# A change to a kernel

A Trainium2 kernel in raw Bass. Each change is traced through the code before it is run; then its result is given, and at the end why.

## The inputs

From the reference program:

~~~python
kernel_name = 'mk_adj_ffn_d1_adj_512_6ccd2b'
~~~

The reference program's inputs, by name, type and shape:

~~~text
x: float32 [3327, 512]
adj: float32 [3327, 3327]
L0_gnn_w: float32 [512, 512]
L0_ffn_gw1: float32 [512, 256]
L0_ffn_gb1: float32 [256]
L0_ffn_gw2: float32 [256, 8]
L0_ffn_gb2: float32 [8]
L0_ffn_we1: float32 [8, 512, 1024]
L0_ffn_be1: float32 [8, 1024]
L0_ffn_we2: float32 [8, 1024, 512]
L0_ffn_be2: float32 [8, 512]
~~~

## The kernel

This version passes the check below. Parts that the changes do not touch are left out, as marked.

~~~python
import concourse.bass as bass
from concourse import mybir
from contextlib import ExitStack
F32 = mybir.dt.float32
F32R = mybir.dt.float32r
BF16 = mybir.dt.bfloat16
I32 = mybir.dt.int32
U32 = mybir.dt.uint32
ALU = mybir.AluOpType
ACT = mybir.ActivationFunctionType
AX = mybir.AxisListType
P = 128
N_TOK = 3327
NT = -(-N_TOK // P)
NP = NT * P
D = 512
DC = D // P
GH = 256
GC = GH // P
E = 8
# ... lines 21 to 29 left out
ROWS = NP + S_ROWS
SLOTS = (E + 1) * CAP
CW = 512
CT = CW // P
NCH = -(-NP // CW)
RING = 4
def build(nc, x, adj, adj_t, w, gw1, gb1, gw2, gb2, we1, be1, we2, be2, out):
    ctx = ExitStack()
    with ctx:
        arena = [-(-nc.sbuf_base // 32) * 32]
        def at(name, shape, dt):
            n = 1
            for k in shape[1:]:
                n *= k
            size = -(-n * (2 if dt == BF16 else 4) // 32) * 32
            t = nc.alloc_sbuf_tensor_at(name, shape, dt, offset=arena[0])
            arena[0] += size
            return t
        def sem(name):
            return ctx.enter_context(nc.semaphore(name))
        ident = at("ident", [P, P], F32)
# ... lines 51 to 53 left out
        ln_add = at("ln_add", [P, 2], F32)
# ... lines 55 to 57 left out
        tok_id = at("tok_id", [P, NT], I32)
        base0 = at("base0", [P, E], F32)
        base = at("base", [P, E], F32)
        common_end = arena[0]
        xs_hi = at("xs_hi", [P, NT, D], F32R)
        xs_lo = at("xs_lo", [P, NT, D], F32R)
        xs_end = arena[0]
        a_raw = at("a_raw", [P, RING, CW], F32)
# ... lines 66 to 85 stand in the diff
        mv2 = at("mv2", [P, 2, 2], F32)
        pk2 = at("pk2", [P, 2, 1], F32)
        rstd2 = at("rstd2", [P, 2, 1], F32)
# ... lines 89 to 114 left out
        past = at("past", [P, STEPS, E], F32)
        past_t = at("past_t", [P, STEPS, E], F32)
# ... lines 117 to 138 stand in the diff
        arena[0] = common_end
        w1_raw = at("w1_raw", [P, DC, H], F32)
        w2_raw = at("w2_raw", [P, HC, D], F32)
        w1_hi = at("w1_hi", [P, DC, H], F32R)
        w1_lo = at("w1_lo", [P, DC, H], F32R)
        w2_hi = at("w2_hi", [P, HC, D], F32R)
        w2_lo = at("w2_lo", [P, HC, D], F32R)
        x_g = at("x_g", [P, SJ, D], F32)
# ... lines 147 to 150 left out
        y_sb = at("y_sb", [P, SJ, D], F32)
        be1_sb = at("be1_sb", [P, HC], F32)
        be2_sb = at("be2_sb", [P, D], F32)
        list_g = at("list_g", [P, SJ, 2], I32)
        list_y = at("list_y", [P, SJ, 2], I32)
# ... lines 156 to 161 stand in the diff
        const_ld = sem("const_ld")
# ... lines 163 to 169 stand in the diff
        mv_done = sem("mv_done")
        scl_done = sem("scl_done")
        xn_done = sem("xn_done")
        xs_hi_done = sem("xs_hi_done")
        xs_lo_done = sem("xs_lo_done")
# ... lines 175 to 182 stand in the diff
        mt_ready = sem("mt_ready")
        mt_hi_done = sem("mt_hi_done")
        mt_lo_done = sem("mt_lo_done")
        y_ready = sem("y_ready")
        neg_done = sem("neg_done")
        exp_done = sem("exp_done")
        x1_done = sem("x1_done")
        mv2_done = sem("mv2_done")
        rstd2_done = sem("rstd2_done")
        xl_done = sem("xl_done")
        x1_st = [sem(f"x1_st{i}") for i in range(2)]
        xln_st = [sem(f"xln_st{i}") for i in range(2)]
# ... lines 195 to 231 left out
        ye_ready = sem("ye_ready")
        yb_done = sem("yb_done")
# ... lines 234 to 259 stand in the diff
            for p in range(N_PAIR):
                for name, fn in stages:
                    found.setdefault(pair_at[p] + STAGE[name] + shift, []).append((fn, p))
            return found
        def run(found, u):
            for fn, p in found.pop(u, ()):
                fn(p)
# ... lines 267 to 286 stand in the diff
                        sp.wait_ge(xn_done, NT - 1 + q)
# ... lines 288 to 312 stand in the diff
            finish(post)
            sp.wait_ge(phase1, 2)
            def step_loads(s, first):
                row = sp.value_load(sched[0:1, s, 0:1], min_val=0, max_val=SLOTS - S_ROWS)
                ex = sp.value_load(sched[0:1, s, 1:2], min_val=0, max_val=E - 1)
                if not first:
                    sp.wait_ge(xg_ld, 32 * s)
                sp.dma_start(list_g[:, :, :], lists[bass.ds(row, S_ROWS), :]
                             .rearrange("(p j) c -> p j c", p=P)).then_inc(lg_ld, 16)
                for m in range(4):
                    if not first:
                        sp.wait_ge(w1_lo_done, 4 * (s - 1) + m + 1)
# ... lines 325 to 327 left out
                if not first:
                    sp.wait_ge(gelu_done, HC * s)
                sp.dma_start(be1_sb[:, :], be1[bass.ds(ex, 1), :, :]
                             .rearrange("o p n -> (o p) n")).then_inc(be1_ld, 16)
                for m in range(4):
                    if not first:
                        sp.wait_ge(w2_lo_done, 4 * (s - 1) + m + 1)
# ... lines 335 to 341 left out
        def _(pool):
            own = [0]
            def link(ins):
                own[0] += 1
                ins.then_inc(pool_own, 1)
                pool.wait_ge(pool_own, own[0])
            pool.memset(ident[:, :], 0.0).then_inc(pool_own, 1)
            pool.memset(ones[:, :], 1.0).then_inc(pool_own, 1)
            pool.memset(ones_bf[:, :], 1.0).then_inc(pool_own, 1)
            pool.memset(ln_add[:, 0:1], EPS).then_inc(pool_own, 1)
            pool.memset(ln_add[:, 1:2], 1.0).then_inc(pool_own, 1)
# ... lines 353 to 366 left out
            link(pool.iota(tok_id[:, :], [[P, NT]], base=0, channel_multiplier=1))
            link(pool.iota(pre[:, :, 0], [[1, PRE]], base=0, channel_multiplier=PRE))
            pool.nop().then_inc(consts, 1)
            pool.dma_start(xln[NP:ROWS, :].rearrange("(j p) n -> p j n", p=P), zrow[:, :, :]).then_inc(pre_st, 16)
            pool.dma_start(out[NP:ROWS, :].rearrange("(j p) n -> p j n", p=P), zrow[:, :, :]).then_inc(pre_st, 16)
            pool.wait_ge(pre_rdy, 1)
            pool.dma_start(lists.rearrange("(p c) k -> p c k", p=P), pre[:, :, :]).then_inc(pre_st, 16)
# ... lines 374 to 400 stand in the diff
                pool.wait_ge(route_done, p + 1)
                if p == 0:
# ... lines 403 to 408 left out
                            in_=pay[:, p % 2, q, k, :], in_offset=None).then_inc(list_st, 16)
            for j in range(NT):
# ... lines 411 to 424 stand in the diff
                pool.wait_ge(xln_st[q], 16 * N_PAIR)
            pool.nop().then_inc(phase1, 1)
# ... lines 427 to 434 left out
            def gather(s, first):
                pool.wait_ge(lg_ld, 16 * s + 16)
                if not first:
                    pool.wait_ge(xe_ready, SJ * s)
                pool.sem_inc(waited, 1)
                for jj in range(SJ):
                    pool.indirect_dma_start(
                        out=x_g[:, jj, :], out_offset=None, in_=xln[:, :],
                        in_offset=bass.IndirectOffsetOnAxis(
                            ap=list_g[:, jj, 0:1].bitcast(U32), axis=0)).then_inc(xg_ld, 16)
            def add_rows(s):
                for jj in range(SJ):
                    pool.wait_ge(yw_done, SJ * s + jj + 1)
                    pool.sem_inc(waited, 1)
                    pool.indirect_dma_start(
                        out=out[:, :], out_offset=bass.IndirectOffsetOnAxis(
# ... lines 451 to 476 stand in the diff
                    act.activation(xt_hi[:, :, q * P:(q + 1) * P],
                                   bank[BY + q][:, :].rearrange("p (c n) -> p c n", c=DC),
# ... lines 479 to 484 stand in the diff
            def exp_logits(p):
                act.wait_ge(lc_done, p + 1)
# ... lines 487 to 518 stand in the diff
                act.wait_ge(w1_ld[m], 16 * s + 16)
                if not first:
                    act.wait_ge(h_ready, HC * (s - 1) + 2 * m + 2)
                act.activation(w1_hi[:, :, m * 256:(m + 1) * 256], w1_raw[:, :, m * 256:(m + 1) * 256],
                               ACT.Copy).then_inc(w1_hi_done, 1)
            def w2_split(s, m, first):
# ... lines 525 to 530 left out
                act.activation(w2_hi[:, 2 * m:2 * m + 2, :], w2_raw[:, 2 * m:2 * m + 2, :],
                               ACT.Copy).then_inc(w2_hi_done, 1)
            def xe_split(s):
                for jj in range(SJ):
                    act.wait_ge(xe_ready, SJ * s + jj + 1)
                    act.activation(xe_hi[:, :, jj * P:(jj + 1) * P],
                                   bank[jj][:, :].rearrange("p (c n) -> p c n", c=DC),
                                   ACT.Copy).then_inc(xe_hi_done, 1)
            def step(s, nxt):
                act.wait_ge(be1_ld, 16 * s + 16)
                for m in range(4):
# ... lines 542 to 547 left out
                    act.activation(h_hi[:, 2 * m:2 * m + 2, :], hb[:, :].rearrange("p (k n) -> p k n", k=2),
                                   ACT.Copy).then_inc(h_hi_done, 1)
# ... lines 550 to 565 left out
        def _(dve):
            own = [0]
            def link(ins):
                own[0] += 1
                ins.then_inc(dve_own, 1)
                dve.wait_ge(dve_own, own[0])
            dve.wait_ge(consts, 1)
            link(dve.tensor_scalar(pre[:, :, 0], pre[:, :, 0], S_ROWS - 1, None, ALU.bitwise_and))
            link(dve.tensor_scalar(pre[:, :, 0], pre[:, :, 0], float(DUMMY), None, ALU.add))
# ... lines 575 to 581 stand in the diff
                dve.bn_aggr(mv[:, j, :], stat6[:, j % 2, :]).then_inc(mv_done, 1)
            def xs_make(j):
                dve.wait_ge(scl_done, j + 1)
                dve.wait_ge(mv_done, j + 1)
                if j >= 2:
                    dve.wait_ge(xs_lo_done, j - 1)
                dve.tensor_scalar(x_n[:, j % 2, :], x_in[:, j % 2, :], mv[:, j, 0:1], scl[:, j:j + 1],
                                  ALU.subtract, ALU.mult).then_inc(xn_done, 1)
            def xs_rest(j):
# ... lines 591 to 636 stand in the diff
                    dve.tensor_tensor(xt_lo[:, :, q * P:(q + 1) * P],
                                      bank[BY + q][:, :].rearrange("p (c n) -> p c n", c=DC),
                                      xt_hi[:, :, q * P:(q + 1) * P].bitcast(F32),
# ... lines 640 to 645 stand in the diff
                dve.tensor_tensor(lc[:, :, :], lg[:, :, :], lmax[:, :].unsqueeze(2).to_broadcast([P, 2, E]),
                                  ALU.subtract).then_inc(lc_done, 1)
                dve.wait_ge(le_done, p + 1)
                link(dve.tensor_reduce(lsum[:, :], le[:, :, :], AX.X, ALU.add))
                link(dve.reciprocal(lrec[:, :], lsum[:, :]))
                link(dve.tensor_tensor(prob[:, :, :], le[:, :, :], lrec[:, :].unsqueeze(2).to_broadcast([P, 2, E]),
                                       ALU.mult))
                for q in range(2):
                    link(dve.max(top[:, q, :], prob[:, q, :]))
                dve.tensor_tensor(pd[:, :], top[:, :, 1], top[:, :, 0], ALU.subtract).then_inc(pd_done, 1)
# ... lines 656 to 661 left out
                dve.tensor_tensor(mask[:, :, :], hot[:, :, 0, :], hot[:, :, 1, :], ALU.add).then_inc(mask_done, 1)
# ... lines 663 to 666 left out
            def slots(p):
# ... lines 668 to 671 left out
                link(dve.tensor_tensor(pick[:, :, :, :], hot[:, :, :, :],
                                       rb[:, :, :].unsqueeze(2).to_broadcast([P, 2, TOP_K, E]), ALU.mult))
                link(dve.tensor_reduce(slotf[:, :, :], pick[:, :, :, :], AX.X, ALU.add))
# ... lines 675 to 677 left out
                link(dve.tensor_copy(pay[:, b, :, :, 0],
                                     tok_id[:, 2 * p:2 * p + 2].unsqueeze(2).to_broadcast([P, 2, TOP_K])))
# ... lines 680 to 715 stand in the diff
            link(dve.tensor_scalar(tiles_i[:, :], tiles_i[:, :], S_ROWS.bit_length() - 1, None,
                                   ALU.logical_shift_right))
            link(dve.tensor_copy(tiles_f[:, :], tiles_i[:, :]))
            link(dve.tensor_copy(cum[:, 0, :], tiles_f[:, :]))
            for n, d in enumerate((1, 2, 4)):
                link(dve.tensor_copy(cum[:, n + 1, 0:d], cum[:, n, 0:d]))
                link(dve.tensor_tensor(cum[:, n + 1, d:E], cum[:, n, d:E], cum[:, n, 0:E - d], ALU.add))
# ... lines 723 to 735 left out
            def w1_rest(s, m):
                dve.wait_ge(w1_hi_done, 4 * s + m + 1)
                dve.tensor_tensor(w1_lo[:, :, m * 256:(m + 1) * 256], w1_raw[:, :, m * 256:(m + 1) * 256],
                                  w1_hi[:, :, m * 256:(m + 1) * 256].bitcast(F32),
                                  ALU.subtract).then_inc(w1_lo_done, 1)
            def w2_rest(s, m):
                dve.wait_ge(w2_hi_done, 4 * s + m + 1)
                dve.tensor_tensor(w2_lo[:, 2 * m:2 * m + 2, :], w2_raw[:, 2 * m:2 * m + 2, :],
                                  w2_hi[:, 2 * m:2 * m + 2, :].bitcast(F32),
                                  ALU.subtract).then_inc(w2_lo_done, 1)
            def xe_rest(s):
                for jj in range(SJ):
                    dve.wait_ge(xe_hi_done, SJ * s + jj + 1)
                    dve.tensor_tensor(xe_lo[:, :, jj * P:(jj + 1) * P],
                                      bank[jj][:, :].rearrange("p (c n) -> p c n", c=DC),
                                      xe_hi[:, :, jj * P:(jj + 1) * P].bitcast(F32),
                                      ALU.subtract).then_inc(xe_lo_done, 1)
            def weigh(s, first):
                dve.wait_ge(be2_ld, 16 * s + 16)
                dve.wait_ge(ly_ld, 16 * s + 16)
                for jj in range(SJ):
                    dve.wait_ge(ye_ready, SJ * s + jj + 1)
                    if not first:
                        dve.wait_ge(y_add, 16 * (SJ * (s - 1) + jj + 1))
                    dve.tensor_tensor(y_sb[:, jj, :], bank[6 + jj][:, :], be2_sb[:, :], ALU.add).then_inc(yb_done, 1)
                    dve.wait_ge(yb_done, SJ * s + jj + 1)
                    dve.tensor_scalar(y_sb[:, jj, :], y_sb[:, jj, :], list_y[:, jj, 1:2].bitcast(F32), None,
                                      ALU.mult).then_inc(yw_done, 1)
            def step(s, nxt, earlier):
                for m in range(4):
                    dve.wait_ge(h_hi_done, 4 * s + m + 1)
                    dve.tensor_tensor(h_lo[:, 2 * m:2 * m + 2, :], bank[2 + m][:, :].rearrange("p (k n) -> p k n", k=2),
                                      h_hi[:, 2 * m:2 * m + 2, :].bitcast(F32), ALU.subtract).then_inc(h_lo_done, 1)
# ... lines 769 to 788 left out
        def _(pe):
            def three(dst, a_h, a_l, b_h, b_l, start, stop):
                pe.matmul(dst, a_h, b_h, start=start, stop=False)
                pe.matmul(dst, a_h, b_l, start=False, stop=False)
                return pe.matmul(dst, a_l, b_h, start=False, stop=stop)
# ... lines 794 to 815 stand in the diff
                for q in range(2):
                    pe.wait_ge(xl_done, 2 * p + q + 1)
                    for d in range(DC):
                        last = pe.transpose(bank[BY + q][:, d * P:(d + 1) * P], x_n[:, q, d * P:(d + 1) * P],
                                            ident[:, :])
                    last.then_inc(xt_ready, 1)
            def gate(p):
                pe.wait_ge(xt_lo_done, 2 * p + 2)
                if p > 0:
                    pe.wait_ge(g_done, GC * p)
                for hb in range(GC):
                    for d in range(DC):
                        last = three(bank[BG][:, hb * 256:(hb + 1) * 256],
                                     gw1_hi[:, d, hb * P:(hb + 1) * P], gw1_lo[:, d, hb * P:(hb + 1) * P],
                                     xt_hi[:, d, :], xt_lo[:, d, :], d == 0, d == DC - 1)
# ... lines 831 to 836 stand in the diff
                    for hb in range(GC):
                        last = pe.matmul(bank[BS][:, L_AT + q * E:L_AT + (q + 1) * E], g_t[:, hb, q * P:(q + 1) * P],
                                         gw2_sb[:, hb, :], start=hb == 0, stop=hb == GC - 1)
                last.then_inc(l_ready, 1)
            def ranks(p):
                pe.wait_ge(mask_done, p + 1)
                r = bank[BS]
# ... lines 844 to 848 left out
                          stop=True).then_inc(r_ready, 1)
# ... lines 850 to 869 stand in the diff
            pe.wait_ge(phase1, 2)
            def transpose_xe(s, first):
                if not first:
                    pe.wait_ge(xe_lo_done, SJ * s)
                for jj in range(SJ):
                    pe.wait_ge(xg_ld, 16 * (SJ * s + SJ))
                    for d in range(DC):
                        last = pe.transpose(bank[jj][:, d * P:(d + 1) * P], x_g[:, jj, d * P:(d + 1) * P],
                                            ident[:, :])
                    last.then_inc(xe_ready, 1)
            def step(s, nxt, first):
                pe.wait_ge(xe_lo_done, SJ * s + SJ)
                for k in range(HC):
# ... lines 883 to 886 left out
                    for d in range(DC):
                        last = three(bank[2 + k // 2][:, k % 2 * 256:k % 2 * 256 + 256],
                                     w1_hi[:, d, k * P:(k + 1) * P], w1_lo[:, d, k * P:(k + 1) * P],
                                     xe_hi[:, d, :], xe_lo[:, d, :], d == 0, d == DC - 1)
                    last.then_inc(h_ready, 1)
# ... lines 892 to 895 left out
                for k in range(HC):
# ... lines 897 to 899 left out
                    for jj in range(SJ):
                        last = three(bank[6 + jj][:, :], h_hi[:, k, jj * P:(jj + 1) * P], h_lo[:, k, jj * P:(jj + 1) * P],
                                     w2_hi[:, k, :], w2_lo[:, k, :], k == 0, k == HC - 1)
                        if k == HC - 1:
                            last.then_inc(ye_ready, 1)
                        elif k % 2 and jj == SJ - 1:
                            last.then_inc(w2_used, 1)
# ... lines 907 to 911 left out
def kernel(x, adj, L0_gnn_w, L0_ffn_gw1, L0_ffn_gb1, L0_ffn_gw2, L0_ffn_gb2, L0_ffn_we1, L0_ffn_be1,
# ... lines 913 to 936 left out
    args = [nc.dram_tensor(n, a.shape, mb.dt.from_np(a.dtype), kind="ExternalInput").ap() for n, a in arrays.items()]
    args.append(nc.dram_tensor("out_rows", (ROWS, D), F32, kind="ExternalOutput").ap())
# ... lines 939 to 941 left out
~~~

## The check

Each version is built for the chip and then run in the instruction-level simulator with its race detector on. The run must end, and the outputs must be finite and agree with the reference within bounds. A version can fail by a data race, a semaphore race, a deadlock, NaN or inf, wrong values, a read of memory that it has not written, or a refusal by the build. The simulator fills memory that was never written with NaN and refuses most reads of bytes that still belong to an earlier tile.

## Change 1, to the kernel above

~~~diff
--- before.py
+++ after.py
@@ -66,20 +66,18 @@
         a_hi = at("a_hi", [P, RING, CW], F32R)
         a_lo = at("a_lo", [P, RING, CW], F32R)
         m_at = arena[0]
-        m_raw = at("m_raw", [P, 2, CT, D], F32)
-        mt_at = arena[0]
-        mt_hi = at("mt_hi", [P, 2, DC, P], F32R)
-        mt_lo = at("mt_lo", [P, 2, DC, P], F32R)
+        m_raw = at("m_raw", [P, 3, CT, D], F32)
+        mt_hi = at("mt_hi", [P, DC, P], F32R)
+        mt_lo = at("mt_lo", [P, DC, P], F32R)
         x_in = at("x_in", [P, 2, D], F32)
         x_n = at("x_n", [P, 2, D], F32)
-        e_at = arena[0]
-        e_buf = at("e_buf", [P, 2, D], F32)
         stat6 = at("stat6", [P, 2, 6], F32)
         mv = at("mv", [P, NT, 2], F32)
         pk = at("pk", [P, 2, 2], F32)
         rs = at("rs", [P, NT, 2], F32)
         scl = at("scl", [P, NT], F32)
-        deg = at("deg", [P, NT], F32)
+        deg = at("deg", [P, NT, 2], F32)
+        deg1 = at("deg1", [P, 2, 1], F32)
         gb1_sb = at("gb1_sb", [P, GC], F32)
         gw2_sb = at("gw2_sb", [P, GC, E], F32)
         gb2_sb = at("gb2_sb", [P, E], F32)
@@ -117,22 +115,26 @@
         s_e = at("s_e", [P, STEPS], F32)
         s_t = at("s_t", [P, STEPS], F32)
         s_r = at("s_r", [P, STEPS, 2], F32)
-        rows_at = arena[0]
-        row_in = at("row_in", [P, 2, NP], F32)
-        rows_end = arena[0]
-        arena[0] = rows_at
-        w_hi = at("w_hi", [P, DC, D], F32R)
-        w_lo = at("w_lo", [P, DC, D], F32R)
-        gw1_hi = at("gw1_hi", [P, DC, GH], F32R)
-        xt_hi = at("xt_hi", [P, DC, 2 * P], F32R)
-        g_t = at("g_t", [P, GC, 2 * P], F32)
-        arena[0] = max(arena[0], rows_end)
-        gw1_lo = at("gw1_lo", [P, DC, GH], F32R)
-        xt_lo = at("xt_lo", [P, DC, 2 * P], F32R)
+        HALF = NP // 2
+        shared = arena[0]
+        row_in = at("row_in", [P, 3, HALF], F32)
+        m_late = at("m_late", [P, CT, D], F32)
+        late_end = arena[0]
         def over(name, shape, dt, place):
             return nc.alloc_sbuf_tensor_at(name, shape, dt, offset=place)
-        w_raw = over("w_raw", [P, DC, D], F32, mt_at)
-        gw1_raw = over("gw1_raw", [P, DC, GH], F32, e_at)
+        arena[0] = shared
+        w_raw = over("w_raw", [P, DC, D], F32, arena[0])
+        w_lo = at("w_lo", [P, DC, D], F32R)
+        gw1_raw = over("gw1_raw", [P, DC, GH], F32, arena[0])
+        gw1_lo = at("gw1_lo", [P, DC, GH], F32R)
+        w_hi = at("w_hi", [P, DC, D], F32R)
+        assert arena[0] <= shared + 3 * HALF * 4 + 512
+        arena[0] = max(arena[0], shared + 3 * HALF * 4)
+        xt_hi = at("xt_hi", [P, DC, 2 * P], F32R)
+        xt_lo = at("xt_lo", [P, DC, 2 * P], F32R)
+        arena[0] = max(arena[0], late_end)
+        gw1_hi = at("gw1_hi", [P, DC, GH], F32R)
+        g_t = at("g_t", [P, GC, 2 * P], F32)
         PRE = SLOTS // P
         pre = over("pre", [P, PRE, 2], I32, m_at)
         zrow = over("zrow", [P, SJ, D], F32, m_at + CT * D * 4)
@@ -156,6 +158,7 @@
         bank = [ctx.enter_context(nc.psum_tensor(f"bank{b}", [P, 512], F32)) for b in range(8)]
         BY, BG, BS = 4, 6, 7
         L_AT, R_AT, C_AT = 0, 32, 64
+        m_dram = nc.dram_tensor("m_dram", (P, CT, D), F32).ap()
         xln = nc.dram_tensor("xln", (ROWS, D), F32).ap()
         lists = nc.dram_tensor("lists", (SLOTS, 2), I32).ap()
         consts = sem("consts")
@@ -163,7 +166,7 @@
         w_ld = sem("w_ld")
         a_ld = [sem(f"a_ld{i}") for i in range(RING)]
         x_ld = [sem(f"x_ld{i}") for i in range(2)]
-        row_ld = [sem(f"row_ld{i}") for i in range(2)]
+        row_ld = [sem(f"row_ld{i}") for i in range(3)]
         pre_st = sem("pre_st")
         pre_rdy = sem("pre_rdy")
         deg_done = sem("deg_done")
@@ -175,8 +178,10 @@
         a_hi_done = sem("a_hi_done")
         a_lo_done = sem("a_lo_done")
         unit_done = sem("unit_done")
-        m_ready = sem("m_ready")
-        m_evac = sem("m_evac")
+        bank_full = sem("bank_full")
+        bank_read = sem("bank_read")
+        late_st = sem("late_st")
+        late_ld = sem("late_ld")
         m_full = sem("m_full")
         w_hi_done = sem("w_hi_done")
         w_lo_done = sem("w_lo_done")
@@ -234,26 +239,41 @@
         yw_done = sem("yw_done")
         y_add = sem("y_add")
         waited = sem("waited")
-        units = [(0, j, c) for j in range(NT) for c in range(2)]
-        for g in range(1, NCH - 1):
-            units += [(g, j, g + 1) for j in range(NT)]
+        LATE = 3
+        M_AT = {0: 0, 1: 1, 2: 2, LATE: 1, 4: 0, 5: 2, 6: 0}
+        turns = [((2, 3), 0, 3), ((0, 1), 0, 6), ((2, 3), 3, 9), ((0, 1), 6, 12), ((2, 3), 9, 15),
+                 ((0, 1), 12, 18), ((2, 3), 15, 21), ((0, 1), 18, NT), ((2, 3), 21, NT)]
+        units = []
+        for cs, j0, j1 in turns:
+            units += [(0, j, c, j == j0, j == j1 - 1) for j in range(j0, j1) for c in cs]
+        for g in range(1, NCH - 3):
+            units += [(g, j, g + 3, j == 0, j == NT - 1) for j in range(NT)]
         NU = len(units)
-        first_unit = {}
-        for u, (g, j, c) in enumerate(units):
-            first_unit.setdefault(g, u)
-        NG = NCH - 1
         N_PAIR = NT // 2
+        FIRST = next(u for u, v in enumerate(units) if v[0] == 1)
         def chunk_tiles(c):
             return min(CT, NT - c * CT)
-        pair_at, todo = {}, {1: [0, 1, 2, 3]}
-        for g in range(2, NG):
-            todo[g] = [2 * g, 2 * g + 1]
-        for g, pairs in todo.items():
-            for n, p in enumerate(pairs):
-                pair_at[p] = first_unit[g] + 1 + n * (5 if g == 1 else 12)
-        LAST = N_PAIR - 1
-        pair_at[LAST] = NU + 8
-        STAGE = {"mt": 1, "y0": 2, "y1": 3, "xt": 5, "gate": 6, "logit": 7, "rank": 8}
+        def bank_no(g, c, i):
+            return (c % 2 * CT if g == 0 else 0) + i
+        full = [(u, v[2], i) for u, v in enumerate(units) if v[4] for i in range(chunk_tiles(v[2]))]
+        number = {(u, i): n + 1 for n, (u, c, i) in enumerate(full)}
+        def before_bank(u, b):
+            ns = [n + 1 for n, (v, c, i) in enumerate(full) if v < u and bank_no(units[v][0], c, i) == b]
+            return ns[-1] if ns else 0
+        last_turn = {c: u for u, c, i in full}
+        first_turn = {}
+        for u, c, i in full:
+            first_turn.setdefault(c, u)
+        need = {}
+        for u, v in enumerate(units):
+            need.setdefault(v[1], u)
+        row_at = {}
+        for j in range(NT):
+            row_at.setdefault(max(0, min(4 * (j - 2), need[j] - 2)), []).append(j)
+        pair_at = {p: FIRST + 1 + 7 * p for p in range(N_PAIR)}
+        pair_at[N_PAIR - 1] += 3
+        STAGE = {"mt": 0, "y0": 1, "elu0": 2, "y1": 3, "elu1": 4, "norm1": 5, "xt": 6, "gate": 7,
+                 "logit": 8, "rank": 9}
         REACT = RING
         def events(stages, shift):
             found = {}
@@ -267,20 +287,32 @@
         def finish(found):
             for u in sorted(found):
                 run(found, u)
-        def bank_of(g, c, i):
-            return bank[(c * CT if g == 0 else 0) + i]
         def dinv(t):
             return rs[:, t, 1:2]
         def wait_unit(eng, u):
-            if units[u][1] == NT - 1:
-                eng.wait_ge(m_ready, min((units[u][2] + 1) * CT, NT))
+            if units[u][4]:
+                eng.wait_ge(bank_full, number[u, chunk_tiles(units[u][2]) - 1])
             else:
-                eng.wait_ge(unit_done, sum(1 for v in units[:u + 1] if v[1] < NT - 1))
+                eng.wait_ge(unit_done, sum(1 for v in units[:u + 1] if not v[4]))
+        def m_tile(t):
+            return m_raw[:, M_AT[t // CT], t % CT, :]
         block = ctx.enter_context(nc.Block())
         @block.sync
         def _(sp):
-            def load_x(t, q, n):
-                sp.dma_start(x_in[:, q, :], x[t * P:(t + 1) * P, :]).then_inc(x_ld[q], 16)
+            def load_rows(j):
+                if j >= 2:
+                    sp.wait_ge(xn_done, j - 1)
+                sp.dma_start(x_in[:, j % 2, :], x[j * P:(j + 1) * P, :]).then_inc(x_ld[j % 2], 16)
+                for h in range(2):
+                    n = 2 * j + h
+                    if n >= 3:
+                        sp.wait_ge(deg_done, n - 2)
+                    sp.dma_start(row_in[:, n % 3, :], adj[j * P:(j + 1) * P, h * HALF:(h + 1) * HALF])\
+                      .then_inc(row_ld[n % 3], 16)
+            def load_weights():
+                sp.wait_ge(deg_done, 2 * NT)
+                sp.dma_start(w_raw[:, :, :], w.rearrange("(c p) n -> p c n", p=P)).then_inc(w_ld, 16)
+                sp.dma_start(gw1_raw[:, :, :], gw1.rearrange("(c p) n -> p c n", p=P)).then_inc(w_ld, 16)
             def load_pair_x(p):
                 for q in range(2):
                     if p == 0:
@@ -288,25 +320,28 @@
                     else:
                         sp.wait_ge(x1_st[q], 16 * p)
                         sp.wait_ge(xl_done, 2 * p - 1 + q)
-                    load_x(2 * p + q, q, p)
-            post = events([("y0", load_pair_x)], 2)
-            for u, (g, j, c) in enumerate(units):
+                    t = 2 * p + q
+                    sp.dma_start(x_in[:, q, :], x[t * P:(t + 1) * P, :]).then_inc(x_ld[q], 16)
+            def load_late():
+                sp.wait_ge(late_st, 16)
+                sp.wait_ge(x1_done, 2 * CT)
+                sp.dma_start(m_raw[:, M_AT[LATE], :, :], m_dram).then_inc(late_ld, 16)
+            post = events([("y0", load_pair_x)], 4)
+            post.setdefault(pair_at[3] + 12, []).append((lambda p: load_late(), None))
+            post.setdefault(need[NT - 1] + 8, []).append((lambda p: load_weights(), None))
+            for u, (g, j, c, first, last) in enumerate(units):
                 run(post, u)
-                if g == 0 and c == 0:
-                    if j >= 2:
-                        sp.wait_ge(xn_done, j - 1)
-                    load_x(j, j % 2, j)
-                    if j >= 2:
-                        sp.wait_ge(deg_done, j - 1)
-                    sp.dma_start(row_in[:, j % 2, :], adj[j * P:(j + 1) * P, :]).then_inc(row_ld[j % 2], 16)
+                if u == 0:
+                    load_rows(0)
+                for jj in row_at.get(u, ()):
+                    if jj + 1 < NT:
+                        load_rows(jj + 1)
                 if u >= RING:
                     sp.wait_ge(a_lo_done, u - RING + 1)
                 n = chunk_tiles(c) * P
                 sp.dma_start(a_raw[:, u % RING, 0:n],
                              adj_t[j * P:(j + 1) * P, c * CW:c * CW + n]).then_inc(a_ld[u % RING], 16)
                 if u == 3:
-                    sp.dma_start(w_raw[:, :, :], w.rearrange("(c p) n -> p c n", p=P)).then_inc(w_ld, 16)
-                    sp.dma_start(gw1_raw[:, :, :], gw1.rearrange("(c p) n -> p c n", p=P)).then_inc(w_ld, 16)
                     sp.dma_start(gw2_sb[:, :, :], gw2.rearrange("(c p) n -> p c n", p=P)).then_inc(const_ld, 16)
                     sp.dma_start(gb1_sb[:, :], gb1).then_inc(const_ld, 16)
                     sp.dma_start(gb2_sb[:, :], gb2.partition_broadcast(P)).then_inc(const_ld, 16)
@@ -374,27 +409,30 @@
             def norm_scale(j):
                 k = j % 2
                 pool.wait_ge(mv_done, j + 1)
-                pool.wait_ge(deg_done, j + 1)
+                pool.wait_ge(deg_done, 2 * j + 2)
                 link(pool.tensor_tensor(pk[:, k, 0:1], mv[:, j, 1:2], ln_add[:, 0:1], ALU.add))
-                link(pool.tensor_tensor(pk[:, k, 1:2], deg[:, j:j + 1], ln_add[:, 1:2], ALU.add))
+                link(pool.tensor_tensor(deg1[:, k, :], deg[:, j, 0:1], deg[:, j, 1:2], ALU.add))
+                link(pool.tensor_tensor(pk[:, k, 1:2], deg1[:, k, :], ln_add[:, 1:2], ALU.add))
                 link(pool.tensor_tensor(rs[:, j, :], pk[:, k, :], ln_pow[:, :], ALU.pow))
                 pool.tensor_tensor(scl[:, j:j + 1], rs[:, j, 0:1], rs[:, j, 1:2], ALU.mult).then_inc(scl_done, 1)
             def add_self(c):
                 for i in range(chunk_tiles(c)):
                     t = c * CT + i
-                    pool.wait_ge(m_evac, t + 1)
-                    pool.tensor_tensor(m_raw[:, c % 2, i, :], m_raw[:, c % 2, i, :],
-                                       xs_lo[:, t, :].bitcast(F32), ALU.add).then_inc(m_full, 1)
-            def norm2(p):
-                for q in range(2):
-                    t = 2 * p + q
+                    m = m_late[:, i, :] if c == LATE else m_tile(t)
+                    pool.wait_ge(bank_read, number[last_turn[c], i])
+                    link(pool.tensor_tensor(m, m, xs_hi[:, t, :].bitcast(F32), ALU.add))
+                    pool.tensor_tensor(m, m, xs_lo[:, t, :].bitcast(F32), ALU.add).then_inc(m_full, 1)
+                if c == LATE:
+                    pool.wait_ge(m_full, (LATE + 1) * CT)
+                    pool.dma_start(m_dram, m_late[:, :, :]).then_inc(late_st, 16)
+            def norm2(p, q):
+                for t in (2 * p + q,):
                     pool.wait_ge(mv2_done, t + 1)
                     link(pool.tensor_tensor(pk2[:, q, :], mv2[:, q, 1:2], ln_add[:, 0:1], ALU.add))
                     pool.tensor_tensor(rstd2[:, q, :], pk2[:, q, :], ln_pow[:, 0:1], ALU.pow).then_inc(rstd2_done, 1)
                     pool.dma_start(out[t * P:(t + 1) * P, :], x_in[:, q, :]).then_inc(x1_st[q], 16)
-            def store_rows(p):
-                for q in range(2):
-                    t = 2 * p + q
+            def store_rows(p, q):
+                for t in (2 * p + q,):
                     pool.wait_ge(xl_done, t + 1)
                     pool.dma_start(xln[t * P:(t + 1) * P, :], x_n[:, q, :]).then_inc(xln_st[q], 16)
             def scatter_lists(p):
@@ -411,14 +449,15 @@
                 norm_scale(j)
             work = []
             for c in range(NCH):
-                g = max(c - 1, 0)
-                work.append((first_unit.get(g + 1, NU), 0, add_self, c))
+                work.append((last_turn[c] + REACT, 0, add_self, (c,)))
             for p in range(N_PAIR):
-                work.append((pair_at[p] + STAGE["y1"], 1, norm2, p))
-                work.append((pair_at[p] + STAGE["xt"], 2, store_rows, p))
-                work.append((pair_at[p] + STAGE["rank"], 3, scatter_lists, p))
-            for _, _, fn, n in sorted(work, key=lambda v: v[:2]):
-                fn(n)
+                work.append((pair_at[p] + STAGE["elu0"] + REACT, 1, norm2, (p, 0)))
+                work.append((pair_at[p] + STAGE["y1"] + REACT, 2, store_rows, (p, 0)))
+                work.append((pair_at[p] + STAGE["elu1"] + REACT, 1, norm2, (p, 1)))
+                work.append((pair_at[p] + STAGE["norm1"] + REACT, 2, store_rows, (p, 1)))
+                work.append((pair_at[p] + STAGE["rank"] + REACT, 3, scatter_lists, (p,)))
+            for _, _, fn, args in sorted(work, key=lambda v: v[:2]):
+                fn(*args)
             pool.wait_ge(list_st, 16 * 2 * TOP_K * N_PAIR)
             for q in range(2):
                 pool.wait_ge(x1_st[q], 16 * N_PAIR)
@@ -451,26 +490,29 @@
                             ap=list_y[:, jj, 0:1].bitcast(U32), axis=0),
                         in_=y_sb[:, jj, :], in_offset=None, compute_op=ALU.add).then_inc(y_add, 16)
                     pool.wait_ge(y_add, 16 * (SJ * s + jj + 1))
+            gather(0, True)
             load_for_y(0)
-            gather(0, True)
             gather(1, False)
             with pool.Fori(1, STEPS - 1) as s:
+                gather(s + 1, False)
                 add_rows(s - 1)
                 load_for_y(s)
-                gather(s + 1, False)
             add_rows(STEPS - 2)
             load_for_y(STEPS - 1)
             add_rows(STEPS - 1)
         @block.scalar
         def _(act):
-            def evac_mt(p):
-                for q in range(2):
-                    act.wait_ge(mt_ready, 2 * p + q + 1)
-                    act.activation(mt_hi[:, q, :, :], bank[BY + q][:, :].rearrange("p (c n) -> p c n", c=DC),
-                                   ACT.Copy).then_inc(mt_hi_done, 1)
+            def evac_mt(p, q):
+                t = 2 * p + q
+                act.wait_ge(mt_ready, t + 1)
+                if t > 0:
+                    act.wait_ge(y_ready, t)
+                act.activation(mt_hi[:, :, :], bank[BY + q][:, :].rearrange("p (c n) -> p c n", c=DC),
+                               ACT.Copy).then_inc(mt_hi_done, 1)
             def exp_neg(p, q):
-                act.wait_ge(neg_done, 2 * p + q + 1)
-                act.activation(e_buf[:, q, :], e_buf[:, q, :], ACT.Exp).then_inc(exp_done, 1)
+                t = 2 * p + q
+                act.wait_ge(neg_done, t + 1)
+                act.activation(m_tile(t), m_tile(t), ACT.Exp).then_inc(exp_done, 1)
             def evac_xt(p):
                 for q in range(2):
                     act.wait_ge(xt_ready, 2 * p + q + 1)
@@ -479,6 +521,7 @@
                                    ACT.Copy).then_inc(xt_hi_done, 1)
             def relu_gate(p):
                 act.wait_ge(g_ready, p + 1)
+                act.wait_ge(const_ld, 48)
                 for hb in range(GC):
                     act.activation(g_t[:, hb, :], bank[BG][:, hb * 256:(hb + 1) * 256], ACT.Relu,
                                    bias=gb1_sb[:, hb:hb + 1]).then_inc(g_done, 1)
@@ -487,32 +530,34 @@
                 act.activation(le[:, :, :], lc[:, :, :], ACT.Exp).then_inc(le_done, 1)
                 act.wait_ge(pd_done, p + 1)
                 act.activation(pe2[:, :], pd[:, :], ACT.Exp).then_inc(pe2_done, 1)
-            post = events([("mt", evac_mt), ("y0", lambda p: exp_neg(p, 0)), ("y1", lambda p: exp_neg(p, 1)),
+            post = events([("mt", lambda p: evac_mt(p, 0)), ("y0", lambda p: evac_mt(p, 1)),
+                           ("y0", lambda p: exp_neg(p, 0)), ("y1", lambda p: exp_neg(p, 1)),
                            ("xt", evac_xt), ("gate", relu_gate), ("logit", exp_logits)], REACT)
-            act.wait_ge(const_ld, 48)
+            def split_weights(_):
+                act.wait_ge(w_ld, 32)
+                act.activation(w_hi[:, :, :], w_raw[:, :, :], ACT.Copy).then_inc(w_hi_done, 1)
+                act.activation(gw1_hi[:, :, :], gw1_raw[:, :, :], ACT.Copy).then_inc(w_hi_done, 1)
+            post.setdefault(FIRST - 4, []).append((split_weights, None))
             def degree(j):
-                act.wait_ge(row_ld[j % 2], 16 * (j // 2 + 1))
-                act.activation(row_in[:, j % 2, :], row_in[:, j % 2, :], ACT.Copy,
-                               accum_out=deg[:, j:j + 1]).then_inc(deg_done, 1)
+                for n in (2 * j, 2 * j + 1):
+                    act.wait_ge(row_ld[n % 3], 16 * (n // 3 + 1))
+                    act.activation(row_in[:, n % 3, :], row_in[:, n % 3, :], ACT.Copy,
+                                   accum_out=deg[:, j, n % 2:n % 2 + 1]).then_inc(deg_done, 1)
             def xs_split(j):
                 act.wait_ge(xn_done, j + 1)
                 act.activation(xs_hi[:, j, :], x_n[:, j % 2, :], ACT.Copy).then_inc(xs_hi_done, 1)
             degree(0)
-            for u, (g, j, c) in enumerate(units):
+            for u, (g, j, c, first, last) in enumerate(units):
                 run(post, u)
-                if g == 0 and c == 0:
-                    if j + 1 < NT:
-                        degree(j + 1)
-                    xs_split(j)
+                for jj in row_at.get(u, ()):
+                    xs_split(jj)
+                    if jj + 1 < NT:
+                        degree(jj + 1)
                 n = chunk_tiles(c) * P
                 act.wait_ge(a_ld[u % RING], 16 * (u // RING + 1))
                 if u >= RING:
                     wait_unit(act, u - RING)
                 act.activation(a_hi[:, u % RING, 0:n], a_raw[:, u % RING, 0:n], ACT.Copy).then_inc(a_hi_done, 1)
-                if u == first_unit[1]:
-                    act.wait_ge(w_ld, 32)
-                    act.activation(w_hi[:, :, :], w_raw[:, :, :], ACT.Copy).then_inc(w_hi_done, 1)
-                    act.activation(gw1_hi[:, :, :], gw1_raw[:, :, :], ACT.Copy).then_inc(w_hi_done, 1)
             finish(post)
             act.wait_ge(phase1, 2)
             def w1_split(s, m, first):
@@ -575,7 +620,6 @@
             link(dve.memset(pre[:, :, 1], 0))
             dve.nop().then_inc(pre_rdy, 1)
             link(dve.tensor_copy(base[:, :], base0[:, :]))
-            dve.wait_ge(const_ld, 48)
             def stats(j):
                 dve.wait_ge(x_ld[j % 2], 16 * (j // 2 + 1))
                 link(dve.bn_stats(stat6[:, j % 2, :], x_in[:, j % 2, :]))
@@ -591,46 +635,47 @@
                 dve.wait_ge(xs_hi_done, j + 1)
                 dve.tensor_tensor(xs_lo[:, j, :], x_n[:, j % 2, :], xs_hi[:, j, :].bitcast(F32),
                                   ALU.subtract).then_inc(xs_lo_done, 1)
-            def evac_m(c):
+            def read_banks(u):
+                g, _, c, _, _ = units[u]
                 for i in range(chunk_tiles(c)):
                     t = c * CT + i
-                    dve.wait_ge(m_ready, t + 1)
-                    if c == 0 and i == 0:
+                    m = m_late[:, i, :] if c == LATE else m_tile(t)
+                    dve.wait_ge(bank_full, number[u, i])
+                    if c < 2 and i == 0 and u == first_turn[c]:
                         dve.wait_ge(pre_st, 48)
-                    if c >= 2:
-                        dve.wait_ge(mt_ready, t - 2 * CT + 1)
-                    g = max(c - 1, 0)
-                    dve.tensor_tensor(m_raw[:, c % 2, i, :], bank_of(g, c, i)[:, :],
-                                      xs_hi[:, t, :].bitcast(F32), ALU.add).then_inc(m_evac, 1)
-            def mt_rest(p):
-                for q in range(2):
-                    dve.wait_ge(mt_hi_done, 2 * p + q + 1)
-                    dve.tensor_tensor(mt_lo[:, q, :, :], bank[BY + q][:, :].rearrange("p (c n) -> p c n", c=DC),
-                                      mt_hi[:, q, :, :].bitcast(F32), ALU.subtract).then_inc(mt_lo_done, 1)
+                    src = bank[bank_no(g, c, i)][:, :]
+                    if u == first_turn[c]:
+                        dve.tensor_copy(m, src).then_inc(bank_read, 1)
+                    else:
+                        dve.tensor_tensor(m, m, src, ALU.add).then_inc(bank_read, 1)
+            def mt_rest(p, q):
+                dve.wait_ge(mt_hi_done, 2 * p + q + 1)
+                dve.tensor_tensor(mt_lo[:, :, :], bank[BY + q][:, :].rearrange("p (c n) -> p c n", c=DC),
+                                  mt_hi[:, :, :].bitcast(F32), ALU.subtract).then_inc(mt_lo_done, 1)
             def neg_part(p, q):
                 t = 2 * p + q
                 dve.wait_ge(y_ready, t + 1)
-                dve.tensor_scalar(e_buf[:, q, :], bank[BY + q][:, :], dinv(t), 0.0,
+                dve.tensor_scalar(m_tile(t), bank[BY + q][:, :], dinv(t), 0.0,
                                   ALU.mult, ALU.min).then_inc(neg_done, 1)
-            def elu_norm(p, qs):
-                for q in qs:
-                    t = 2 * p + q
-                    dve.wait_ge(exp_done, t + 1)
-                    link(dve.tensor_scalar(e_buf[:, q, :], e_buf[:, q, :], -1.0, None, ALU.add))
-                    link(dve.scalar_tensor_tensor(e_buf[:, q, :], bank[BY + q][:, :], dinv(t), e_buf[:, q, :],
-                                                  ALU.mult, ALU.max))
-                    dve.wait_ge(x_ld[q], 16 * (NT // 2 + p + 1))
-                    link(dve.tensor_tensor(x_in[:, q, :], e_buf[:, q, :], x_in[:, q, :], ALU.add))
-                    link(dve.bn_stats(stat6[:, q, :], x_in[:, q, :]))
-                    dve.bn_aggr(mv2[:, q, :], stat6[:, q, :]).then_inc(mv2_done, 1)
-                for q in qs:
-                    t = 2 * p + q
-                    dve.wait_ge(rstd2_done, t + 1)
-                    dve.wait_ge(mv2_done, t + 1)
-                    if p > 0:
-                        dve.wait_ge(xln_st[q], 16 * p)
-                    dve.tensor_scalar(x_n[:, q, :], x_in[:, q, :], mv2[:, q, 0:1], rstd2[:, q, :],
-                                      ALU.subtract, ALU.mult).then_inc(xl_done, 1)
+            def elu(p, q):
+                t = 2 * p + q
+                dve.wait_ge(exp_done, t + 1)
+                link(dve.tensor_scalar(m_tile(t), m_tile(t), -1.0, None, ALU.add))
+                link(dve.scalar_tensor_tensor(m_tile(t), bank[BY + q][:, :], dinv(t), m_tile(t),
+                                              ALU.mult, ALU.max))
+                dve.wait_ge(x_ld[q], 16 * (NT // 2 + p + 1))
+                dve.tensor_tensor(x_in[:, q, :], m_tile(t), x_in[:, q, :], ALU.add).then_inc(x1_done, 1)
+                dve.wait_ge(x1_done, t + 1)
+                link(dve.bn_stats(stat6[:, q, :], x_in[:, q, :]))
+                dve.bn_aggr(mv2[:, q, :], stat6[:, q, :]).then_inc(mv2_done, 1)
+            def norm(p, q):
+                t = 2 * p + q
+                dve.wait_ge(rstd2_done, t + 1)
+                dve.wait_ge(mv2_done, t + 1)
+                if p > 0:
+                    dve.wait_ge(xln_st[q], 16 * p)
+                dve.tensor_scalar(x_n[:, q, :], x_in[:, q, :], mv2[:, q, 0:1], rstd2[:, q, :],
+                                  ALU.subtract, ALU.mult).then_inc(xl_done, 1)
             def xt_rest(p):
                 for q in range(2):
                     dve.wait_ge(xt_hi_done, 2 * p + q + 1)
@@ -640,6 +685,7 @@
                                       ALU.subtract).then_inc(xt_lo_done, 1)
             def experts(p):
                 dve.wait_ge(l_ready, p + 1)
+                dve.wait_ge(const_ld, 48)
                 link(dve.tensor_tensor(lg[:, :, :], bank[BS][:, L_AT:L_AT + 2 * E].rearrange("p (q e) -> p q e", q=2),
                                        gb2_sb[:, :].unsqueeze(1).to_broadcast([P, 2, E]), ALU.add))
                 link(dve.tensor_reduce(lmax[:, :], lg[:, :, :], AX.X, ALU.max))
@@ -680,36 +726,33 @@
                 link(dve.tensor_copy(pay[:, b, :, :, 1].bitcast(F32), wts[:, :, :]))
                 dve.tensor_tensor(base[:, :], base[:, :], bank[BS][:, C_AT:C_AT + E], ALU.add).then_inc(route_done, 1)
                 dve.wait_ge(route_done, p + 1)
-            post = events([("mt", mt_rest), ("y0", lambda p: neg_part(p, 0)), ("y1", lambda p: neg_part(p, 1)),
-                           ("y1", lambda p: elu_norm(p, (0, 1))), ("xt", xt_rest),
+            def rest_weights(_):
+                dve.wait_ge(w_hi_done, 2)
+                dve.tensor_tensor(w_lo[:, :, :], w_raw[:, :, :], w_hi[:, :, :].bitcast(F32),
+                                  ALU.subtract).then_inc(w_lo_done, 1)
+                dve.tensor_tensor(gw1_lo[:, :, :], gw1_raw[:, :, :], gw1_hi[:, :, :].bitcast(F32),
+                                  ALU.subtract).then_inc(w_lo_done, 1)
+            post = events([("mt", lambda p: mt_rest(p, 0)), ("y0", lambda p: neg_part(p, 0)),
+                           ("y0", lambda p: mt_rest(p, 1)), ("elu0", lambda p: elu(p, 0)),
+                           ("y1", lambda p: neg_part(p, 1)), ("y1", lambda p: norm(p, 0)),
+                           ("elu1", lambda p: elu(p, 1)), ("norm1", lambda p: norm(p, 1)), ("xt", xt_rest),
                            ("logit", experts), ("rank", slots)], REACT)
-            evac = {}
-            for c in range(NCH):
-                g = max(c - 1, 0)
-                evac.setdefault(first_unit.get(g + 1, NU) + 1, []).append(c)
+            for u in sorted({v for v, _, _ in full}):
+                end = u + 1 if units[u][0] == 0 and u + 1 in {v for v, _, _ in full} else u
+                post.setdefault(end + RING - 1, []).append((read_banks, u))
+            post.setdefault(FIRST - 4, []).append((rest_weights, None))
             stats(0)
-            for u, (g, j, c) in enumerate(units):
-                if g == 0 and c == 0:
-                    if j + 1 < NT:
-                        stats(j + 1)
-                    xs_make(j)
-                    xs_rest(j)
+            for u, (g, j, c, first, last) in enumerate(units):
                 run(post, u)
-                for cc in evac.pop(u, ()):
-                    evac_m(cc)
+                for jj in row_at.get(u, ()):
+                    if jj + 1 < NT:
+                        stats(jj + 1)
+                    xs_make(jj)
+                    xs_rest(jj)
                 n = chunk_tiles(c) * P
                 dve.wait_ge(a_hi_done, u + 1)
                 dve.tensor_tensor(a_lo[:, u % RING, 0:n], a_raw[:, u % RING, 0:n],
                                   a_hi[:, u % RING, 0:n].bitcast(F32), ALU.subtract).then_inc(a_lo_done, 1)
-                if u == first_unit[1]:
-                    dve.wait_ge(w_hi_done, 2)
-                    dve.tensor_tensor(w_lo[:, :, :], w_raw[:, :, :], w_hi[:, :, :].bitcast(F32),
-                                      ALU.subtract).then_inc(w_lo_done, 1)
-                    dve.tensor_tensor(gw1_lo[:, :, :], gw1_raw[:, :, :], gw1_hi[:, :, :].bitcast(F32),
-                                      ALU.subtract).then_inc(w_lo_done, 1)
-            for k in sorted(evac):
-                for cc in evac[k]:
-                    evac_m(cc)
             finish(post)
             link(dve.tensor_tensor(cnt[:, :], base[:, :], base0[:, :], ALU.subtract))
             link(dve.tensor_scalar(tiles_i[:, :], cnt[:, :], float(S_ROWS - 1), None, ALU.add))
@@ -794,22 +837,24 @@
             def transpose_m(p):
                 for q in range(2):
                     t = 2 * p + q
-                    c, i = t // CT, t % CT
-                    pe.wait_ge(m_full, t + 1)
+                    if t // CT == LATE:
+                        pe.wait_ge(late_ld, 16)
+                    else:
+                        pe.wait_ge(m_full, t + 1)
                     if p == 0:
-                        pe.wait_ge(m_evac, 2 * CT)
+                        pe.wait_ge(bank_read, before_bank(NU, BY + 3))
                     else:
                         pe.wait_ge(xt_lo_done, t - 1)
                     for d in range(DC):
                         last = pe.transpose(bank[BY + q][:, d * P:(d + 1) * P],
-                                            m_raw[:, c % 2, i, d * P:(d + 1) * P], ident[:, :])
+                                            m_tile(t)[:, d * P:(d + 1) * P], ident[:, :])
                     last.then_inc(mt_ready, 1)
             def project(p, q):
                 t = 2 * p + q
                 pe.wait_ge(mt_lo_done, t + 1)
                 pe.wait_ge(w_lo_done, 2)
                 for d in range(DC):
-                    last = three(bank[BY + q][:, :], mt_hi[:, q, d, :], mt_lo[:, q, d, :],
+                    last = three(bank[BY + q][:, :], mt_hi[:, d, :], mt_lo[:, d, :],
                                  w_hi[:, d, :], w_lo[:, d, :], d == 0, d == DC - 1)
                 last.then_inc(y_ready, 1)
             def transpose_x(p):
@@ -831,6 +876,7 @@
                 last.then_inc(g_ready, 1)
             def logits(p):
                 pe.wait_ge(g_done, GC * (p + 1))
+                pe.wait_ge(const_ld, 48)
                 if p > 0:
                     pe.wait_ge(route_done, p)
                 for q in range(2):
@@ -850,20 +896,19 @@
             post = events([("mt", transpose_m), ("y0", lambda p: project(p, 0)), ("y1", lambda p: project(p, 1)),
                            ("xt", transpose_x), ("gate", gate), ("logit", logits), ("rank", ranks)], 0)
             pe.wait_ge(consts, 1)
-            for u, (g, j, c) in enumerate(units):
-                if c == 0:
-                    pe.wait_ge(xs_lo_done, j + 1)
+            for u, (g, j, c, first, closes) in enumerate(units):
+                pe.wait_ge(xs_lo_done, j + 1)
                 pe.wait_ge(a_lo_done, u + 1)
                 k = u % RING
                 for i in range(chunk_tiles(c)):
-                    if j == 0 and g > 0:
-                        before = 0 if g == 1 else g
-                        pe.wait_ge(m_evac, before * CT + i + 1)
-                    last = three(bank_of(g, c, i)[:, :], a_hi[:, k, i * P:(i + 1) * P], a_lo[:, k, i * P:(i + 1) * P],
-                                 xs_hi[:, j, :], xs_lo[:, j, :], j == 0, j == NT - 1)
-                    if j == NT - 1:
-                        last.then_inc(m_ready, 1)
-                if j < NT - 1:
+                    b = bank_no(g, c, i)
+                    if first and before_bank(u, b):
+                        pe.wait_ge(bank_read, before_bank(u, b))
+                    last = three(bank[b][:, :], a_hi[:, k, i * P:(i + 1) * P], a_lo[:, k, i * P:(i + 1) * P],
+                                 xs_hi[:, j, :], xs_lo[:, j, :], first, closes)
+                    if closes:
+                        last.then_inc(bank_full, 1)
+                if not closes:
                     last.then_inc(unit_done, 1)
                 run(post, u)
             finish(post)
~~~

### Trace

1. The diff, hunk by hunk.
- Buffers: `m_raw` gets 3 slots; `mt_hi`/`mt_lo` become single; `e_buf` is gone; `deg` becomes [P,NT,2]; `deg1` is new.
- Arena: `row_in` becomes 3 half rows; `m_late` is new; `w_raw` lies on `w_lo` and `gw1_raw` on `gw1_lo`; `w_hi`, `xt_hi`, `xt_lo` move.
- Semaphores and DRAM: `m_dram`, `row_ld` x3, `bank_full`, `bank_read`, `late_st`, `late_ld`.
- Schedule: `turns`, `M_AT`, `row_at`, `need`, `pair_at`, `STAGE`.
- SP: `load_rows`, `load_weights`, `load_late`.
- Pool: `norm_scale` sums two halves; `add_self` adds hi and lo; per-q `norm2`/`store_rows`; gather order.
- ACT: per-q `evac_mt`, `exp_neg` on `m_tile`, `split_weights`, two-half `degree`.
- DVE: `read_banks`, `elu`, `norm`, `rest_weights`.
- PE: new bank waits, `late_ld`.

2. Numbers. NT=26, NP=3328, HALF=1664, NCH=7. Turns close at units (4,5), (16,17), (28,29), (40,41), (52,53), (64,65), (76,77), (92,93), (102,103). FIRST=104; chunks 4, 5, 6 close at 129, 155, 181; NU=182.

3. Does the row pipeline stall? `row_at` puts j=0,1,2 at unit 0, then 3 at 4, 4 at 8, ..., 24 at 88, 25 at 90, while `need[25]`=92. At unit 0 SP issues rows 0 to 3. Row 3 waits `xn_done` 2, and n=6 waits `deg_done` 4. ACT reaches `degree(1)` (count 4) after `xs_split(0)`, which needs `scl_done` 1, hence `deg_done` 2 from `degree(0)`. Slot n%3 is reused after `deg_done >= n-2`, so load n-3 has been consumed. The cycle does not close.

4. Do the banks hand over? T1 unit 6 starts bank 0, last closed by unit 4; `before_bank(6,0)`=1. DVE runs `read_banks(4)` and `read_banks(5)` at 5+3=8, before `a_lo` of unit 8. It needs `a_hi_done` 8, and ACT's unit 7 waits only for unit 3. PE waits at 6, DVE frees it at 8 without needing unit 6. At the end of phase 0, `transpose_m(0)` waits for bank 7's last read, done by DVE at 106, reachable from PE's unit 105.

5. Are `m_raw` slots reused too early? Chunk 4 enters slot 0 at DVE unit 132; pair 1's `elu1` is at 112+4+4=120 on DVE. Chunk 5 enters slot 2 at 158, against pair 5 at 148. Chunk 6 enters at 184, against pair 9 at 176. Slot 1 for LATE waits `x1_done` 8. `pre` and `zrow` lie in slots 0 and 1, and c=0,1 wait `pre_st` 48. These hold.

6. The shared region, in bytes from `shared`. `row_in` takes 3*1664*4=19968, so it is [0,19968). `m_late` takes 4*512*4=8192, so it is [19968,28160). After the reset: `w_lo` [0,8192), `gw1_lo` [8192,12288), `w_hi` [12288,20480). The assert permits exactly 19968+512=20480. Then `xt_hi` [20480,24576), `xt_lo` [24576,28672).
So `w_hi[:, 3, 384:512]` lies on `m_late[:, 0, 0:128]`, and `xt_hi`/`xt_lo` cover the rest of `m_late`.

7. Is `m_late` dead when `w_hi` is written? `split_weights` is at ACT unit FIRST-4=100. Chunk 3 has been summed into `m_late` from unit 8 on, with its last turn closing at unit 103. DVE adds that turn at 103+3=106 by `dve.tensor_tensor(m, m, src, ALU.add)`. So the partial sum of tile 12, columns 0 to 127, is replaced by weights at 100. At 106 DVE writes weights plus bank contents back, damaging `w_hi` as well. Both values are wrong on every schedule.

8. Is the sharing at least ordered? ACT's write at 100 comes after the DVE access at 80 through the unit waits, and DVE at 106 comes after `dve.wait_ge(w_hi_done, 2)`. DVE's write at 106 precedes `mt_rest` at 109, hence precedes `project(0,0)` through `mt_lo_done`.
Pool is different. `add_self(3)` (key 107) waits only `bank_read` for tile 12, then writes `m_late[:, 0, :]` twice. PE's `project(0,0)` reads `w_hi[:, 3, :]` after `pe.wait_ge(mt_lo_done, t + 1)` and `w_lo_done` 2. The path to `mt_lo_done` 1 runs through `m_full` 1 only, not 13. Nothing orders Pool's write of those 512 bytes with PE's read. The engines are unsynchronised except through semaphores, as the Trainium skill's architecture overview ("The Big Picture") states, so this is a data race.

9. `xt_hi` against the late store. Pool issues `pool.dma_start(m_dram, m_late[:, :, :]).then_inc(late_st, 16)`, and only SP's `load_late` waits on `late_st`, at unit 126+12=138. ACT's `evac_xt(0)` comes at 105+6+4=115 and waits `xt_ready` only. That chain passes `rstd2_done` from `norm2(0,0)`, which follows the DMA in Pool's program but not its completion. The Trainium skill's DMA page makes the completion semaphore the only evidence that a transfer has finished. So ACT writes `xt_hi`, and DVE later `xt_lo`, over bytes the DMA may still read: a second unordered pair.

10. Remaining places. `w_raw` over `w_lo`: one elementwise DVE subtraction after `w_hi_done` 2 reads and writes the same addresses, and the ACT reads are finished. `load_weights` waits `deg_done` 52, which `degree(25)` gives at unit 88, before the load at 100, so `row_in` is dead. Single `mt_hi`: `act.wait_ge(y_ready, t)` covers PE's reads; `mt_lo` is written after `mt_hi_done`, hence after the same wait. PE runs `project(p,0)` before needing q=1. The const waits moved to the users `relu_gate`, `experts`, `logits`. `gather(s + 1)` before `add_rows(s - 1)` depends on `xe_ready`, part of whose PE loop is left out, so it is not judged.

11. Weighing. No wait cycle shows in phase 0, and no unwritten read. The overlap of `m_late` with `w_hi` gives bad values for certain, but those would count only once outputs are compared. With the race detector on, the Pool write against the PE read of `w_hi`, and the `m_late` store against `xt_hi`, lack any ordering and are met around units 106 to 115, long before outputs exist. The forecast is a data race, with wrong values as the runner-up.

Verdict before the run: it fails with a data race (chance of passing: 4 in 100).

### Result

The version read memory that it had not written, or went out of bounds.

~~~text
RuntimeError: Attempt to read data for sbuf tensor m_late_115 (id: 72) accessed memory that's potentially conflicting with
  - w_hi_120 (line 45, 
~~~

## Trying a fix

Step 7 found it: the refused read of `m_late_115` conflicts with `w_hi_120`, the 512-byte overlap there (the message is cut after "line 45,"). The repair must move `m_late` past `w_hi`, and close step 9's pair with a `late_st` wait before `xt_hi`.

~~~diff
--- before.py
+++ after.py
@@ -119,4 +119,5 @@
         shared = arena[0]
         row_in = at("row_in", [P, 3, HALF], F32)
+        arena[0] += 512
         m_late = at("m_late", [P, CT, D], F32)
         late_end = arena[0]
@@ -515,4 +516,6 @@
                 act.activation(m_tile(t), m_tile(t), ACT.Exp).then_inc(exp_done, 1)
             def evac_xt(p):
+                if p == 0:
+                    act.wait_ge(late_st, 16)
                 for q in range(2):
                     act.wait_ge(xt_ready, 2 * p + q + 1)
~~~

`m_late` becomes [20480,28672) from `shared`: `w_hi` ends where it starts, `xt_hi` and `xt_lo` cover it exactly, and `gw1_hi` keeps its place, so no space is added. ACT waits for the store before `xt_hi`; DVE's `xt_lo` follows through `xt_hi_done`. Pool issues the store at key 107, before `norm2(0, 0)`, so no cycle arises. The remaining risk is a later fault hidden so far, chiefly the new gather order, whose partners are partly left out. Chance of passing: 77 in 100.

The patched version passed the check.

The run confirms both edits together (not on a chip). The 512-byte gap cures the overlap; the `late_st` wait supplies the order that step 9 found missing, though no run tested either hunk alone. ACT gives up overlapping its first `xt_hi` write with the late store. The literal 512 now stands both in the gap and in the assert, and the assert keeps `w_hi` short of `m_late` only while its literal is no larger than the gap's; a computed end of `w_hi` would be sturdier.

## Why change 1 failed

The deciding rule is the check's own: most reads of bytes that now belong to another tensor are refused. The refused read is likely the DVE addition of step 7. Before the change, that region held no running sum: the tiles of M lay in `m_raw`, and there only the row buffers shared bytes with the split weights.

By the code a chip would be harmed too: weights replace part of tile 12's partial sum, and the DVE write then damages `w_hi`.

The trace in hindsight. Step 7 had the cause, with the right bytes and units. Step 11 went wrong: bad values "would count only once outputs are compared". It passed over the stated check, which "refuses most reads of bytes that still belong to an earlier tile"; the message shows that this applies to overlapping raw allocations as well.

Step 7's DVE read at 106 follows the `w_hi` write on every schedule. It also precedes, on the same engine, the `mt_rest` at 109 that `project(0,0)` needs, so it comes before both pairs of steps 8 and 9. The words "no unwritten read" in step 11 hold, but they were the wrong test: those bytes had been written through `w_hi`.

The unordered pairs stand as reasoning; the failing run did not report them. Step 8's pair vanishes in the patched version with the overlap. Step 9's pair still shares its bytes there, but `act.wait_ge(late_st, 16)` in `evac_xt` now orders it.

To carry over. When a change lays one buffer over another, compute both byte ranges and the last read of the older one; if a new tensor is written there first, and the older one is not written again before it is read, most such reads are refused at once under this check, ahead of later races and output comparison.
